# A change to a kernel

A Trainium2 kernel in raw Bass. Each change is traced through the code before it is run; then its result is given, and at the end why.

## The inputs

From the reference program:

~~~python
kernel_name = 'mk_audio_tower_d4_tok_audfeat512_r4_8f405a'
~~~

The reference program's inputs, by name, type and shape:

~~~text
x: float32 [64, 250, 24]
L0_tok_W: float32 [128, 120]
L0_tok_b: float32 [128]
L0_tok_gamma: float32 [128]
L0_tok_beta: float32 [128]
L0_attn_Lambda_re: float32 [128, 64]
L0_attn_Lambda_im: float32 [128, 64]
L0_attn_P: float32 [128, 64, 2]
L0_attn_B: float32 [128, 64, 2]
L0_attn_C: float32 [128, 64, 2]
L0_attn_D: float32 [128]
L0_attn_log_step: float32 [128]
L0_ffn_W_router: float32 [128, 32]
L0_ffn_b_router: float32 [32]
L0_ffn_W_up: float32 [8, 128, 341]
L0_ffn_b_up: float32 [8, 341]
L0_ffn_W_down: float32 [32, 341, 128]
L0_ffn_b_down: float32 [32, 128]
L1_attn_li_Win: float32 [128, 128]
L1_attn_li_Wrec: float32 [128, 128]
L1_attn_li_tau: float32 [128]
L1_attn_li_b: float32 [128]
L1_attn_li_Wout: float32 [128, 128]
L1_attn_re_Wq: float32 [128, 128]
L1_attn_re_Wk: float32 [128, 128]
L1_attn_re_Wv: float32 [128, 128]
L1_attn_re_Wo: float32 [128, 128]
L1_attn_re_bo: float32 [128]
L1_attn_re_theta: float32 [8]
L1_attn_re_gnw: float32 [128]
L1_attn_re_gnb: float32 [128]
L1_attn_la_Wq: float32 [128, 128]
L1_attn_la_bq: float32 [128]
L1_attn_la_Wk: float32 [128, 128]
L1_attn_la_bk: float32 [128]
L1_attn_la_Wv: float32 [128, 128]
L1_attn_la_bv: float32 [128]
L1_attn_la_Wo: float32 [128, 128]
L1_attn_la_bo: float32 [128]
L1_attn_rt_W1: float32 [32, 128]
L1_attn_rt_b1: float32 [32]
L1_attn_rt_W2: float32 [3, 32]
L1_attn_rt_b2: float32 [3]
L1_attn_fusion_w: float32 [3]
L1_attn_ln_w: float32 [128]
L1_attn_ln_b: float32 [128]
L1_ffn_gate_w: float32 [128, 16]
L1_ffn_w1: float32 [16, 128, 512]
L1_ffn_b1: float32 [16, 512]
L1_ffn_w2: float32 [16, 512, 128]
L1_ffn_b2: float32 [16, 128]
L1_ffn_sw1: float32 [128, 512]
L1_ffn_sb1: float32 [512]
L1_ffn_sw2: float32 [512, 128]
L1_ffn_sb2: float32 [128]
L2_attn_W_slow: float32 [2576, 128]
L2_attn_W_out: float32 [128, 512]
L2_attn_ln_gamma: float32 [128]
L2_attn_ln_beta: float32 [128]
L2_ffn_Wg: float32 [128, 8]
L2_ffn_W1: float32 [8, 128, 256]
L2_ffn_b1: float32 [8, 256]
L2_ffn_W2: float32 [8, 256, 128]
L2_ffn_b2: float32 [8, 128]
L3_attn_pos_emb: float32 [1, 511, 128]
L3_attn_Wq: float32 [128, 128]
L3_attn_bq: float32 [128]
L3_attn_Wk: float32 [128, 128]
L3_attn_bk: float32 [128]
L3_attn_Wv: float32 [128, 128]
L3_attn_bv: float32 [128]
L3_attn_Wp: float32 [128, 128]
L3_attn_bp: float32 [128]
L3_attn_Wo: float32 [128, 128]
L3_attn_bo: float32 [128]
L3_attn_pos_bias_u: float32 [8, 16]
L3_attn_pos_bias_v: float32 [8, 16]
L3_ffn_Wg: float32 [128, 16]
L3_ffn_bg: float32 [16]
L3_ffn_We: float32 [16, 128, 128]
L3_ffn_be: float32 [16, 128]
~~~

## The kernel

This version passes the check below. Parts that the changes do not touch are left out, as marked.

~~~python
import concourse.bass as bass
from concourse import mybir
from contextlib import ExitStack, contextmanager
F32 = mybir.dt.float32
BF16 = mybir.dt.bfloat16
I32 = mybir.dt.int32
U32 = mybir.dt.uint32
ALU = mybir.AluOpType
ACT = mybir.ActivationFunctionType
AX = mybir.AxisListType
B = 64
TIN = 250
DIN = 24
CTX = 5
T = TIN - CTX + 1
# ... lines 16 to 18 left out
NT = N // HT
# ... lines 20 to 26 left out
        self.eng, self.sem, self.n = eng, sem, 0
# ... lines 28 to 41 left out
    def sb(self, name, shape, dt=F32):
        return self.ctx.enter_context(self.nc.sbuf_tensor(f"{self.name}_{name}", shape, dt))
    def ps(self, name, shape, dt=F32):
        return self.ctx.enter_context(self.nc.psum_tensor(f"{self.name}_{name}", shape, dt))
    def sem(self, name):
        s = self.ctx.enter_context(self.nc.semaphore(f"{self.name}_{name}"))
        self.sems.append(s)
        return s
# ... lines 50 to 72 left out
def consts_stage(nc, st, ident):
    ready = st.sem("ident_ready")
    with st.step() as block:
        @block.gpsimd
        def _(pool):
            nc.gpsimd.memset(ident[:], 0.0).then_inc(ready, 1)
            pool.wait_ge(ready, 1)
            nc.gpsimd.affine_select(out=ident[:], in_=ident[:], compare_op=ALU.not_equal, fill=1.0,
                                    base=0, pattern=[[-1, 128]], channel_multiplier=1).then_inc(ready, 1)
# ... lines 82 to 108 left out
        s_sq = st.sem("squared")
        s_var = st.sem("var_ready")
        s_rt = st.sem("root_ready")
        V = nc.vector
# ... lines 113 to 222 left out
def ln_stage(nc, c, name, src, dst, dstT, second=None):
    NG, NB = NT // CT, 5
    with Stage(nc, name) as st:
# ... lines 226 to 238 left out
        s_x = st.sem("x_ready")
        s_tp = st.sem("transposed")
        s_cp = st.sem("xT_ready")
        if second is not None:
            gb = st.sb("gb", [HT, 2, D])
            z = [st.sb(f"z{q}", [HT, CT, D]) for q in range(2)]
            s_z = st.sem("z_ready")
            s_vz = st.sem("z_var_ready")
            s_qz = st.sem("z_root_ready")
        V = nc.vector
# ... lines 249 to 388 left out
def s4_kernel_stage(nc, c, Lre, Lim, P, Bm, C, Dv, log_step, cos, sin, dre, dim, kpad):
    with Stage(nc, "s4k") as st:
# ... lines 391 to 407 left out
        S = st.sb("S", [HT, 2, 2, SN, 8])
# ... lines 409 to 420 left out
        s_sq = st.sem("squared")
        s_sm = st.sem("sums_copied")
        s_out = st.sem("stored")
# ... lines 424 to 543 left out
        with st.step() as block:
            @block.vector
            def _(dve):
# ... lines 547 to 551 left out
                W = [x[:] for x in w]
# ... lines 553 to 590 left out
def s4_conv_stage(nc, c, kpad, H, h_out, xn, xnT):
    NG, NB = NT // CT, 3
    with Stage(nc, "s4c") as st:
        U = st.sb("U", [HT, B, 2, D])
# ... lines 595 to 612 left out
        V = nc.vector
        Uf = U[:].rearrange("p b c d -> p (b c) d")
# ... lines 615 to 697 left out
    with Stage(nc, "lnf") as st:
# ... lines 699 to 710 left out
        s_x = st.sem("x_ready")
# ... lines 712 to 714 left out
        V = nc.vector
# ... lines 716 to 781 left out
def route_stage(nc, c, name, E, cap, xnT, Wr, br, xp, idx_out, cum, ends):
# ... lines 783 to 785 left out
    G = cap // HT
# ... lines 787 to 789 left out
    with Stage(nc, name) as st:
        L = st.sb("L", [HT, TC, E, C])
# ... lines 792 to 801 left out
        before = st.sb("before", [128, 128])
# ... lines 803 to 825 left out
        s_mx = st.sem("max_taken")
        s_ex = st.sem("exp_done")
        s_pr = st.sem("probability")
        s_lg = st.sem("gates_copied")
        s_out = st.sem("stored")
# ... lines 831 to 844 left out
        V = nc.vector
# ... lines 846 to 1003 left out
    G = cap // HT
# ... lines 1005 to 1028 left out
        s_g = [st.pool_sem(f"gathered{k}") for k in range(NX)]
# ... lines 1030 to 1037 left out
        V = nc.vector
# ... lines 1039 to 1149 left out
def shared_stage(nc, c, xnT, sw1, sb1, sw2, sb2, h, h_out, F=512):
# ... lines 1151 to 1153 left out
    with Stage(nc, "shared") as st:
# ... lines 1155 to 1164 left out
        s_x = [st.sem(f"x_loaded{i}") for i in range(NB)]
        s_in = [st.sem(f"h_loaded{i}") for i in range(NB)]
        s_out = [st.sem(f"stored{i}") for i in range(NB)]
# ... lines 1168 to 1247 left out
NH = 8
# ... lines 1249 to 1260 left out
        s_out = st.sem("stored")
# ... lines 1262 to 1284 left out
        S = st.sb("S", [D, B, T])
# ... lines 1286 to 1309 left out
        s_out = st.sem("stored")
        V = nc.vector
# ... lines 1312 to 1408 left out
def mix_weights_stage(nc, c, xnT, W1, b1, W2, b2, fusion, wgt):
    R = D // 4
    with Stage(nc, "mixw") as st:
# ... lines 1412 to 1426 left out
        s_x = st.sem("ready")
        s_act = st.sem("act")
        s_out = st.sem("stored")
        V = nc.vector
        with st.step() as block:
            @block.sync
            def _(sp):
# ... lines 1434 to 1438 left out
                xv = xnT.rearrange("p (b t) -> p b t", b=B)
# ... lines 1440 to 1479 left out
    P = nc.gpsimd
# ... lines 1481 to 1483 left out
        own(P.affine_select(out=v, in_=v, compare_op=ALU.is_ge, fill=0.0, base=0, pattern=[[-HD, NH], [0, wd]], channel_multiplier=1))
        own(P.affine_select(out=v, in_=v, compare_op=ALU.is_ge, fill=0.0, base=HD - 1, pattern=[[HD, NH], [0, wd]], channel_multiplier=-1))
PARTS = (slice(0, 112), slice(112, HT))
def retention_stage(nc, c, xnT, liqT, wt, vecs, theta, wgt, h, h_out):
    G = 16
    HW_ = HD + 1
    KX = D + NH
    with Stage(nc, "ret") as st:
        WOUT, RQ, RK, RV, RO, LQ, LK, LV, LO = range(9)
# ... lines 1493 to 1510 left out
        bc = st.sb("bc", [HT, G, D])
        bt = st.sb("bt", [HT, G, D])
        QM = st.sb("QM", [D, 2, T])
        KT = st.sb("KT", [D, T])
# ... lines 1515 to 1525 left out
        mx = [st.sb(f"mx{k}", [HT, 2, NH]) for k in range(2)]
# ... lines 1527 to 1542 left out
        s_x = [st.sem(f"loaded{k}") for k in range(2)]
        s_lq = st.sem("liquid_loaded")
        s_hb = st.sem("h_loaded")
        s_g = st.sem("product_done")
        s_da = st.sem("act_read")
        s_dd = st.sem("dve_read")
        s_mx = st.sem("max_ready")
        s_ex = st.sem("exp_done")
# ... lines 1551 to 1554 left out
        s_sq = st.sem("squared")
# ... lines 1556 to 1563 left out
        s_out = st.sem("stored")
        V, P = nc.vector, nc.gpsimd
# ... lines 1566 to 1625 left out
        order = [("Q", 0), ("V", 0), ("L", 0)]
# ... lines 1627 to 1637 left out
        with nc.Fori(0, B // G) as i, st.step() as block:
# ... lines 1639 to 1654 left out
            def _(pe):
                def mm(o_, l, r, first=True, last=True):
                    return nc.tensor.matmul(o_, l, r, start=first, stop=last)
                def free(*job):
                    n = at[job]
                    if n >= 4:
                        if on_act[n - 4]:
                            pe.wait_ge(s_da, act_upto(*order[n - 4]))
                        else:
                            pe.wait_ge(s_dd, dve_upto(*order[n - 4]))
                    return ring[n % 4]
# ... lines 1666 to 1731 left out
                def outs(j):
                    p = free("O", j)
                    pe.wait_ge(s_li, j + 1)
                    pe.wait_ge(s_da, act_upto("X", j))
# ... lines 1736 to 1762 left out
            def _(dve):
                own = Chain(dve, s_own)
                full = [D, 2, T]
                def projected(j):
# ... lines 1767 to 1769 left out
                    V.tensor_copy(KT[:], p[:, 1, 0:T]).then_inc(s_dd, 1)
# ... lines 1771 to 1788 left out
                    V.tensor_tensor(sv, slot("S", j, q)[0:HT, :, 0:2 * wd].rearrange("p b (a s) -> p b a s", a=2),
                                    dm[:, f, None, None, 0:wd].to_broadcast([HT, 2, 2, wd]), ALU.mult).then_inc(s_dd, 1)
# ... lines 1791 to 1795 left out
                def maxed(j, f):
                    m = mx[j % 2][:, f, :]
                    own(V.tensor_reduce(m, sc[j % 2][f][:], AX.X, ALU.max))
                    V.tensor_scalar(m, m, -1.0, None, ALU.mult).then_inc(s_mx, 1)
# ... lines 1800 to 1813 left out
                def centred(j):
# ... lines 1815 to 1821 left out
                    V.tensor_tensor(co[:], pv[:, :, :, 0:HD], mu[:].unsqueeze(3).to_broadcast([HT, 2, NH, HD]), ALU.subtract).then_inc(s_dd, 1)
# ... lines 1823 to 1836 left out
                def fused(j):
# ... lines 1838 to 1841 left out
                    V.tensor_tensor(fu[j % 2][:], p[0:HT, 0, 0:2 * D].rearrange("p (f d) -> p f d", f=2),
                                    bc[:, j, None, :].to_broadcast([HT, 2, D]), ALU.add).then_inc(s_dd, 1)
# ... lines 1844 to 1851 left out
                def added(j):
# ... lines 1853 to 1856 left out
                    for f in range(2):
                        V.scalar_tensor_tensor(fu[j % 2][:, f, :], fu[j % 2][:, f, :], mv[j % 2][:, f, 0:1], wv[:, 0, :],
                                               ALU.subtract, ALU.mult).then_inc(s_own, 1)
# ... lines 1860 to 1865 left out
                for j in range(G + 2):
                    front, mid, tail = j < G, 1 <= j <= G, j >= 2
# ... lines 1868 to 1898 left out
            def _(pool):
# ... lines 1900 to 1904 left out
                P.tensor_tensor(bc[:], bc[:], bt[:], ALU.add).then_inc(s_bc, 1)
# ... lines 1906 to 1908 left out
            def _(act):
                def exped(j, f):
                    act.wait_ge(s_mx, 2 * j + f + 1)
# ... lines 1912 to 1914 left out
                    ins.then_inc(s_ex, 1)
# ... lines 1916 to 1925 left out
                def turned(j, q):
# ... lines 1927 to 1933 left out
                    nc.scalar.activation(dst, src, ACT.Copy).then_inc(s_da, 1)
                def squared(j):
# ... lines 1936 to 1946 left out
                def turned_out(j):
                    p = slot("X", j)
                    act.wait_ge(s_g, at["X", j] + 1)
                    for k in range(2):
                        ins = nc.scalar.activation(oT[:, k].rearrange("p f t -> p (f t)"), p[:, k, 0:T], ACT.Copy, scale=mw[:, j, 1 + k:2 + k])
                    ins.then_inc(s_da, 1)
                elu_parts(0)
                for j in range(G + 2):
# ... lines 1955 to 1959 left out
                    if 1 <= j <= G:
                        squared(j - 1)
# ... lines 1962 to 1969 left out
FH = 8
FD = 64
SL = B
PROJ = FH * (5 * FD + 2)
KW = FH * FD
def slow_weights_stage(nc, c, W, dst, Wout, dst_out):
    NR = 5 * KW // 128
    with Stage(nc, "slow") as st:
# ... lines 1978 to 1981 left out
        tp = [st.ps(f"tp{i}", [D, 4, 128]) for i in range(2)]
# ... lines 1983 to 1985 left out
        s_out = st.sem("stored")
        HR = 5 * FD + 2
        src_kind = [0, 1, 3, 2, 4]
        with st.step() as block:
            @block.sync
            def _(sp):
                for n in range(NR):
                    kind, hp = divmod(n, 4)
                    for a in range(2):
                        r = (2 * hp + a) * HR + src_kind[kind] * FD
                        sp.dma_start(w[a * FD:(a + 1) * FD, n, :], W[r:r + FD, :]).then_inc(s_in, 16)
                for hd in range(FH):
                    r = hd * HR + 5 * FD
                    sp.dma_start(w[2 * hd:2 * hd + 2, NR, :], W[r:r + 2, :]).then_inc(s_in, 16)
                sp.dma_start(wo[:], Wout.rearrange("o (c k) -> o c k", c=4)).then_inc(s_in, 16)
                sp.wait_ge(s_cp, NR + 5)
                sp.dma_start(dst[:, 0:5 * KW], wt[:, 0:NR, :].rearrange("p n k -> p (n k)")).then_inc(s_out, 16)
                sp.dma_start(dst[:, 5 * KW:PROJ], wt[:, NR, 0:2 * FH]).then_inc(s_out, 16)
# ... lines 2004 to 2006 left out
            def _(pe):
                pe.wait_ge(s_in, 16 * (2 * NR + FH + 1))
                for n in range(NR + 5):
# ... lines 2010 to 2013 left out
                    elif n == NR:
                        ins = nc.tensor.transpose(tp[n % 2][:, 0, 0:2 * FH], w[0:2 * FH, n, :], c.ident[0:2 * FH, 0:2 * FH])
                    else:
                        ins = nc.tensor.transpose(tp[n % 2][:, 0, :], wo[:, n - NR - 1, :], c.ident[:])
                    ins.then_inc(s_tp, 1)
            @block.vector
            def _(dve):
                for n in range(NR + 5):
                    dve.wait_ge(s_tp, n + 1)
                    if n < NR:
                        ins = nc.vector.tensor_copy(wt[:, n, :], tp[n % 2][:, 0, :])
                    elif n == NR:
                        ins = nc.vector.tensor_copy(wt[:, n, 0:2 * FH], tp[n % 2][:, 0, 0:2 * FH])
                    else:
                        ins = nc.vector.tensor_copy(wot[:, n - NR - 1, :], tp[n % 2][:, 0, :])
                    ins.then_inc(s_cp, 1)
def delta_stage(nc, c, xT, wslow, kr, ur, zz):
    with Stage(nc, "delta") as st:
        X = st.sb("X", [D, SL, T])
        W = st.sb("W", [D, PROJ])
        xc = st.sb("xc", [D, 2, SL])
        QK = st.sb("QK", [128, 5, KW])
        sb_ = st.sb("sb", [128, FH, 2])
        mx = st.sb("mx", [128, 3 * FH])
        sm = st.sb("sm", [128, 3 * FH])
        KT = st.sb("KT", [128, 12, 128])
        maskL = st.sb("maskL", [128, 128])
# ... lines 2041 to 2057 stand in the diff
        s_g = st.sem("product_done")
        s_e = st.sem("product_copied")
        s_m = st.sem("product_masked")
        s_be = st.sem("beta_ready")
        s_mx = st.sem("max_ready")
        s_sh = st.sem("shifted")
        s_ex = st.sem("exp_done")
# ... lines 2065 to 2233 stand in the diff
                                r = slice((1 + kk) * FH, (2 + kk) * FH)
                                V.tensor_tensor(sm[:, r], sm[:, r], sb_[:, :, kk], ALU.mult).then_inc(s_own, 1)
                            own.n += 2
                            dve.wait_ge(s_own, own.n)
                            V.tensor_copy(sm[:, 0:1], sm[:, 0:1]).then_inc(s_sm, 1)
# ... lines 2239 to 2270 stand in the diff
                xv = xT.rearrange("p (b t) -> p b t", b=B)
                for k in range(8):
                    sp.dma_start(X[:, 8 * k:8 * k + 8, :], xv[:, 8 * k:8 * k + 8, :]).then_inc(s_w, 16)
                sp.dma_start(W[:], wslow[:, :]).then_inc(s_w, 16)
                sp.wait_ge(s_w, 16 * 9)
            @block.gpsimd
            def _(pool):
                own = Chain(pool, s_own)
                own(nc.gpsimd.memset(maskZ[:], 1.0))
                own(nc.gpsimd.memset(maskZ[0:64, 64:128], 0.0))
                own(nc.gpsimd.memset(maskZ[64:128, 0:64], 0.0))
                own(nc.gpsimd.affine_select(out=maskU[:], in_=maskZ[:], compare_op=ALU.is_gt, fill=0.0, base=0,
                                            pattern=[[1, 128]], channel_multiplier=-1))
                own(nc.gpsimd.affine_select(out=maskL[:], in_=maskZ[:], compare_op=ALU.is_gt, fill=0.0, base=0,
                                            pattern=[[-1, 128]], channel_multiplier=1))
                own(nc.gpsimd.affine_select(out=maskZ[:], in_=maskZ[:], compare_op=ALU.is_ge, fill=0.0, base=0,
                                            pattern=[[1, 128]], channel_multiplier=-1))
# ... lines 2288 to 2300 stand in the diff
    GROUPS = ((0, 62), (62, 61))
    TG = 62
    CP = 2 * TG
    WQ = 16 * 34
    with Stage(nc, "recur") as st:
        K = [st.sb(f"K{a}", [CP, SL, FD]) for a in range(2)]
        U = [st.sb(f"U{a}", [128, TG, FD]) for a in range(2)]
        Hh = [st.sb(f"H{a}", [CP, SL, FD]) for a in range(2)]
        pr = [st.sb(f"pr{a}", [CP, SL, FD]) for a in range(2)]
        W = [st.sb(f"W{a}", [128, 4 * WQ]) for a in range(2)]
        par = st.sb("par", [128, 2])
        e = [st.sb(f"e{a}", [CP, FD]) for a in range(2)]
        w = [st.sb(f"w{a}", [CP, SL, 2]) for a in range(2)]
        dot = [st.sb(f"dot{a}", [CP, SL]) for a in range(2)]
        mx = [st.sb(f"mx{a}", [CP, 1]) for a in range(2)]
        rs = [st.sb(f"rs{a}", [CP, 1]) for a in range(2)]
        ri = [st.sb(f"ri{a}", [CP, 1]) for a in range(2)]
        wT = [st.ps(f"wT{a}", [128, 512]) for a in range(2)]
        acc = [st.ps(f"acc{a}", [128, 512]) for a in range(2)]
        s_in = [st.sem(f"loaded{k}") for k in range(NL)]
        s_own = [st.sem(f"own{a}") for a in range(2)]
        s_dot = [st.sem(f"dots{a}") for a in range(2)]
        s_tr = [st.sem(f"turned{a}") for a in range(2)]
        s_dg = [st.sem(f"spread{a}") for a in range(2)]
        s_sum = [st.sem(f"summed{a}") for a in range(2)]
        s_mx = [st.sem(f"max{a}") for a in range(2)]
        s_ex = [st.sem(f"exp{a}") for a in range(2)]
        s_out = st.sem("stored")
        V = nc.vector
        with st.step() as block:
            @block.vector
            def _(dve):
                for a in range(2):
                    V.memset(W[a][:], 0.0).then_inc(s_own[0], 1)
                V.tensor_reduce(par[:], c.ident[:].rearrange("p (s h) -> p h s", h=2), AX.X, ALU.add).then_inc(s_own[0], 1)
                dve.wait_ge(s_own[0], 3)
        with nc.Fori(0, FH // 2) as i, nc.Fori(0, 2) as half, st.step() as block:
            @block.sync
            def _(sp):
                chains = lambda t, a: t[i, bass.ds(half * HT + GROUPS[a][0], GROUPS[a][1])].rearrange("t h s d -> (t h) s d")
                for k in range(NL):
                    r = slice(k * SC, (k + 1) * SC)
                    for a, (t0, tg) in enumerate(GROUPS):
                        for p in (slice(0, 112), slice(112, 2 * tg)):
                            sp.dma_start(K[a][p, r, :], chains(kr, a)[p, r, :]).then_inc(s_in[k], 16)
                            sp.dma_start(Hh[a][p, r, :], chains(zz, a)[p, r, :]).then_inc(s_in[k], 16)
                        sp.dma_start(U[a][2 * SC * k:2 * SC * (k + 1), 0:tg, :],
                                     ur[i].rearrange("s h t d -> (s h) t d")[2 * SC * k:2 * SC * (k + 1), bass.ds(half * HT + t0, tg), :]).then_inc(s_in[k], 16)
                for k in range(NL):
                    r = slice(k * SC, (k + 1) * SC)
                    for a, (t0, tg) in enumerate(GROUPS):
                        sp.wait_ge(s_mx[a], (k + 1) * SC)
                        for p in (slice(0, 112), slice(112, 2 * tg)):
                            sp.dma_start(hs[i].rearrange("s t h d -> (t h) s d")[bass.ds(half * (2 * HT) + 2 * t0 + p.start, p.stop - p.start), r, :],
# ... lines 2355 to 2357 left out
            def _(act):
                def spread(a, t):
                    n, tg = t + 1, GROUPS[a][1]
                    act.wait_ge(s_tr[a], n)
                    nc.scalar.activation(W[a][0:2 * n, 0:34 * TG].rearrange("p (m x) -> p m x", x=34)[:, 0:tg, 0:2],
                                         wT[a][0:2 * n, 0:2 * tg].rearrange("p (m h) -> p m h", h=2), ACT.Copy).then_inc(s_dg[a], 1)
                def exped(a, t):
                    cp = 2 * GROUPS[a][1]
                    act.wait_ge(s_mx[a], t + 1)
                    nc.scalar.activation(e[a][0:cp], Hh[a][0:cp, t, :], ACT.Exp, bias=mx[a][0:cp, 0:1],
                                         accum_out=rs[a][0:cp, 0:1]).then_inc(s_ex[a], 1)
# ... lines 2369 to 2376 left out
            def _(pe):
                for t in range(SL):
                    n = t + 1
                    for a, (t0, tg) in enumerate(GROUPS):
# ... lines 2381 to 2387 left out
                        for j in range(16):
                            for q in range(4):
                                m = 16 * q + j
                                if m < tg:
                                    ins = nc.tensor.matmul(acc[a][32 * q:32 * q + 32, 0:FD], W[a][0:2 * n, WQ * q + 32 * j:WQ * q + 32 * j + 32],
                                                           U[a][0:2 * n, m, :], start=(j == 0), stop=(j == 15 or m + 1 == tg))
                        ins.then_inc(s_sum[a], 1)
            @block.vector
            def _(dve):
                own = [Chain(dve, s_own[a]) for a in range(2)]
                def dots(a, t):
                    n, cp = t + 1, 2 * GROUPS[a][1]
                    if t:
                        dve.wait_ge(s_ex[a], t)
                    V.tensor_tensor(pr[a][0:cp, 0:n, :], K[a][0:cp, 0:n, :], e[a][0:cp, None, :].to_broadcast([cp, n, FD]), ALU.mult).then_inc(s_own[a], 1)
# ... lines 2403 to 2410 left out
                def finish(a, t):
# ... lines 2412 to 2414 left out
                    V.tensor_reduce(mx[a][0:cp], Hh[a][0:cp, t, :], AX.X, ALU.max, negate=True).then_inc(s_mx[a], 1)
# ... lines 2416 to 2427 left out
def delta_out_stage(nc, c, hs, wout, xn, h, h_out):
    NG, NB = B // 2, 3
    EDGE = (slice(0, 112), slice(112, HT))
    with Stage(nc, "dout") as st:
# ... lines 2432 to 2441 left out
        s_out = [st.sem(f"stored{q}") for q in range(NB)]
# ... lines 2443 to 2454 left out
        with st.step() as block:
# ... lines 2456 to 2502 left out
            def _(act):
                for n in range(4 * NG):
# ... lines 2505 to 2507 left out
                    nc.scalar.activation(tT[n % 2][:], tp[n % 4][:, :, 0:HT], ACT.Copy).then_inc(s_cp, 1)
# ... lines 2509 to 2525 left out
def choice_stage(nc, c, xn, xnT, Wg, W1, b1, W2, b2, h, h_out):
    NQ, NB = NT // CT, 4
    NP, NL = B // 2, 3
    EDGE = (slice(0, 112), slice(112, HT))
    with Stage(nc, "choice") as st:
        L = st.sb("L", [HT, 2, B, CE])
# ... lines 2532 to 2549 left out
        P = [st.sb(f"P{i}", [HT, 2, 2, CE, CS]) for i in range(2)]
# ... lines 2551 to 2555 left out
        gp = [st.ps(f"gp{i}", [128, 512]) for i in range(2)]
# ... lines 2557 to 2562 left out
        s_x = [st.sem(f"x_loaded{i}") for i in range(NL)]
        s_h = [st.sem(f"h_loaded{i}") for i in range(NL)]
        s_out = [st.sem(f"stored{i}") for i in range(NL)]
# ... lines 2566 to 2569 left out
        s_mx = st.sem("max_taken")
        s_ex = st.sem("exp_done")
# ... lines 2572 to 2577 left out
        s_g = st.sem("gathered")
# ... lines 2579 to 2587 left out
        V = nc.vector
        with st.step() as block:
            @block.sync
            def _(sp):
# ... lines 2592 to 2597 left out
                for k in range(2):
# ... lines 2599 to 2601 left out
                    sp.dma_start(bd[k * CS:(k + 1) * CS, :, :], bass.AP(b2.tensor, k * D, [[0, CS], [2 * D, CE // 2], [1, D]])).then_inc(s_we, 16)
# ... lines 2603 to 2685 left out
        with st.step() as block:
# ... lines 2687 to 2705 left out
            def _(pe):
# ... lines 2707 to 2758 left out
                for i in range(NP):
                    more = i + 1 < NP
# ... lines 2761 to 2833 left out
RP = 2 * T - 1
WB = T + HT - 1
def position_stage(nc, c, pos, Wp, bp, pT):
    with Stage(nc, "pos") as st:
# ... lines 2838 to 2846 left out
        s_x = st.sem("ready")
        s_out = st.sem("stored")
# ... lines 2849 to 2872 left out
def relative_stage(nc, c, xnT, pT, Wq, bq, Wk, bk, Wv, bv, Wo, bo, pu, pv_, scr, h, h_out):
    SCALE = HD ** -0.5
    G = 8
# ... lines 2876 to 2878 left out
    with Stage(nc, "rel") as st:
# ... lines 2880 to 2888 left out
        xc = st.sb("xc", [D, G, T])
# ... lines 2890 to 2892 left out
        KT = st.sb("KT", [D, T])
# ... lines 2894 to 2897 left out
        mx = [st.sb(f"mx{k}", [HT, 2, NH]) for k in range(2)]
# ... lines 2899 to 2907 left out
        s_g = st.sem("product_done")
# ... lines 2909 to 2913 left out
        s_mx = st.sem("max_ready")
        s_ex = st.sem("exp_done")
        s_hx = st.sem("h_biased")
        s_out = st.sem("stored")
        V = nc.vector
# ... lines 2919 to 2955 left out
        def step_of(new, cur):
# ... lines 2957 to 2959 left out
            order = proj(0)
# ... lines 2961 to 2975 left out
            with st.step() as block:
# ... lines 2977 to 3012 left out
                def _(pe):
                    def mm(o_, l, r, first=True, last=True):
                        return nc.tensor.matmul(o_, l, r, start=first, stop=last)
                    def free(*job):
                        n = at[job]
                        if n >= 4:
                            if on_act[n - 4]:
                                pe.wait_ge(s_da, act_upto(*order[n - 4]))
                            else:
                                pe.wait_ge(s_dd, dve_upto(*order[n - 4]))
                        return ring[n % 4]
# ... lines 3024 to 3124 left out
                            V.tensor_tensor(Vp[j % 2][:], slot("V", j)[0:HT, 0, 0:2 * D].rearrange("p (f d) -> p f d", f=2).unsqueeze(2).to_broadcast(four),
                                            mk[:, None, :, :].to_broadcast(four), ALU.mult).then_inc(s_dd, 1)
# ... lines 3127 to 3132 left out
                        V.tensor_tensor(sv, sv, slot("S", j, q)[0:HT, :, 0:2 * T], ALU.add).then_inc(s_dd, 1)
# ... lines 3134 to 3208 left out
def last_stage(nc, c, Wg, bg, We, be, h, out):
# ... lines 3210 to 3213 left out
    with Stage(nc, "last") as st:
# ... lines 3215 to 3224 left out
        be_ = st.sb("be", [E, D])
# ... lines 3226 to 3244 left out
        s_x = st.sem("x_ready")
# ... lines 3246 to 3248 left out
        s_z = st.sem("gate_ready")
        s_act = st.sem("exp_done")
        s_hx = st.sem("choice_wide")
        s_g = [st.pool_sem(f"gathered{k}") for k in range(8)]
        s_dn = st.sem("expert_done")
        s_y = st.sem("y_ready")
        s_out = st.sem("stored")
        V = nc.vector
# ... lines 3257 to 3407 left out
def build_audio_tower(nc, a, out):
    scratch = lambda name, *shape, dt=F32: nc.dram_tensor(name, list(shape), dt).ap()
# ... lines 3410 to 3416 left out
    kr, zz = (scratch(n, FH // 2, T, 2, SL, FD) for n in ("kr", "zz"))
    ur, hs = scratch("ur", FH // 2, SL, 2, T, FD), scratch("hs", FH // 2, SL, T, 2, FD)
    pT, scr = scratch("pT", D, RP + 1), scratch("scr", 2 * B, HT, NH, WB)
    of = lambda layer: (lambda *names: [a[f"{layer}_{n}"] for n in names])
    with Stage(nc, "const") as st:
# ... lines 3422 to 3426 left out
        with Stage(nc, "front") as st:
# ... lines 3428 to 3430 left out
            cum, ends = scratch("cum", 32 * NT, HT), scratch("ends", 32 * NT)
# ... lines 3432 to 3483 left out
~~~

## The check

Each version is built for the chip and then run in the instruction-level simulator with its race detector on. The run must end, and the outputs must be finite and agree with the reference within bounds. A version can fail by a data race, a semaphore race, a deadlock, NaN or inf, wrong values, a read of memory that it has not written, or a refusal by the build. The simulator fills memory that was never written with NaN and refuses most reads of bytes that still belong to an earlier tile. The race detector takes semaphore waits and drains, with what follows from them, as order. Queue order serves between TensorE's matmuls and transposes, except in the row-tile case below; on another engine it does not order a compute instruction's write after an earlier compute instruction's read, whatever the distance. It also counts as data races, when nothing orders them, two engines on one PSUM bank and 32-partition quadrant, reads included; two matmuls from different row tiles of one tiling mode into one bank and quadrant; and two Pool instructions in which different Q7 cores both read or both write the same 16 partitions, the cores being counted from each operand's start partition. A wait on an engine's compute instruction covers its earlier compute instructions. Most reads of SBUF or PSUM bytes last written under another tensor's name are refused, padding included.

## Change 1, to the kernel above

~~~diff
--- before.py
+++ after.py
@@ -2041,17 +2041,17 @@
         maskU = st.sb("maskU", [128, 128])
         maskZ = st.sb("maskZ", [128, 128])
         half_mask = [st.sb(f"hm{what}", [128, FD]) for what in "ULZ"]
-        lvl = [(st.sb(f"B{k}{g}{p}", [128, 4, 2, FD]), st.sb(f"U{k}{g}{p}", [128, 4, FD]))
-               for p in range(2) for k in range(2) for g in range(2)]
-        first = lambda k, g: lvl[2 * k + g]
-        later = lambda k, l: lvl[4 + 2 * k + l % 2]
+        first = [[st.sb(f"B{k}{g}", [128, 4, 3, FD]) for g in range(2)] for k in range(2)]
+        later = [[st.sb(f"B{k}l{x}", [128, 4, 3, FD]) for x in range(3)] for k in range(2)]
+        level = lambda k, g, l: first[k][g] if l == 0 else later[k][(1, 0, 1, 2)[l - 1]]
         P = [st.sb(f"P{k}", [128, 4, FD]) for k in range(2)]
-        az = [st.sb(f"az{g}", [128, 4, FD]) for g in range(2)]
+        az = [[st.sb(f"az{q}{g}", [128, 4, FD]) for g in range(2)] for q in range(2)]
         Uf = st.sb("Uf", [128, 4, 2, FD])
         Z = st.sb("Z", [128, 4, 2, FD])
         gp = [st.ps(f"gp{i}", [128, 512]) for i in range(2)]
-        pR = [[st.ps(f"pR{k}{p}", [128, 8, FD]) for p in range(2)] for k in range(2)]
-        pS = [st.ps(f"pS{k}", [128, 4, 2, FD]) for k in range(2)]
+        pT = [st.ps(f"pT{k}", [128, 8, FD]) for k in range(2)]
+        pM = [st.ps(f"pM{k}", [128, 4, 2, FD]) for k in range(2)]
+        pS = [st.ps(f"pS{k}", [128, 8, FD]) for k in range(2)]
         s_w = st.sem("weights")
         s_own = st.sem("own")
         s_x = st.sem("x_ready")
@@ -2065,169 +2065,232 @@
         s_sm = st.sem("scale_ready")
         s_k = st.sem("keys_ready")
         s_v = st.sem("values_ready")
-        s_R = [st.sem(f"applied{k}") for k in range(2)]
-        s_S = [st.sem(f"squared{k}") for k in range(2)]
+        s_S = [st.sem(f"squared_applied{k}") for k in range(2)]
+        s_T = [st.sem(f"tail{k}") for k in range(2)]
+        s_dt = [st.sem(f"tail_read{k}") for k in range(2)]
         s_dv = [st.sem(f"applied_read{k}") for k in range(2)]
         s_ac = [st.sem(f"squared_read{k}") for k in range(2)]
         s_z = st.sem("z_read")
         s_out = st.sem("stored")
         s_out2 = st.sem("keys_stored")
         V = nc.vector
-        SQ = 4
-        LV = SQ + 3
-        slots = [(g, l, k) for g in range(2) for l in range(LV) for k in range(2)]
+        SQ, TL = 4, 3
         HALF = [slice(0, 64), slice(64, 128)]
+        NH_, NM, NG_, NE, NV = 2 * SQ, 10, 15, 9, 4
         PROJ_AT = {0: 0, 1: 1, 2: 2, 3: 3, 4: 4, 5: 5}
         TURN_AT = {16: 0, 17: 1, 18: 2}
         GRAM_AT = {19: 0, 20: 1, 21: 2, 22: 3, 23: 4, 24: 5}
         PROJ_READ = {s + 1: j for s, j in PROJ_AT.items()}
         TURN_READ = {s + 1: j for s, j in TURN_AT.items()}
         MASK_AT = {s + 1: j for s, j in GRAM_AT.items() if j < 5}
-        MASK_AT[len(slots) - 1] = 5
+        MASK_AT[27] = 5
         MAX_AT, EXP_AT, SUM_AT = 5, 9, 12
         VAL_AT = {7: (0, 0), 8: (1, 0), 16: (0, 1), 17: (1, 1)}
-        def step_of(new, old, done):
+        MASKED = [2, 4, 5, 7, 9, 10]
+        def entries(pairs):
+            order = []
+            for G in range(2 * pairs):
+                for x in range(SQ):
+                    for k in range(2):
+                        order.append((G // 2, 14 * (G % 2) + len(order) % 14, ("head", G, x, k)))
+                        if x < TL:
+                            order.append((G // 2, 14 * (G % 2) + len(order) % 14, ("tail", G - 1, x, k) if G else None))
+            for x in range(TL):
+                for k in range(2):
+                    order.append((pairs, 28, ("tail", 2 * pairs - 1, x, k)))
+            return order
+        def step_of(base, solves, preps):
+            work = entries(solves) if solves else [(0, n, None) for n in range(28)]
             with st.step() as block:
-                solve, prep = old is not None, new is not None
                 @block.tensor
                 def _(pe):
                     def mm(o, l, r):
                         return nc.tensor.matmul(o, l, r, start=True, stop=True)
-                    def free(n):
+                    def head(G, l, k):
+                        j, g = divmod(G, 2)
+                        now = level(k, g, l)
+                        if l == 0 and j:
+                            pe.wait_ge(s_m, NM * (j - 1) + MASKED[3 * g + k])
+                            pe.wait_ge(s_v, NV * (j - 1) + 2 * g + k + 1)
+                        if SQ * G + l:
+                            pe.wait_ge(s_ac[k], SQ * G + l)
+                            pe.wait_ge(s_dv[k], SQ * G + l)
+                        more = slice(1, 3) if l < SQ - 1 else slice(2, 3)
+                        for a in range(4):
+                            for h in HALF:
+                                mm(pM[k][h, a, more.start - 1:2, :], now[h, a, 0, :], now[h, a, more, :])
+                            for x, h in enumerate(HALF):
+                                ins = mm(pS[k][HALF[1 - x], a, :], now[h, a, 1, :], now[h, a, 0, :])
+                        ins.then_inc(s_S[k], 1)
+                    def tail(G, m, k):
+                        now = level(k, G % 2, SQ)
+                        if m == 0:
+                            pe.wait_ge(s_ac[k], SQ * (G + 1))
+                            pe.wait_ge(s_dv[k], SQ * (G + 1))
+                            if G and k == 0:
+                                pe.wait_ge(s_z, G)
+                        if TL * G + m:
+                            pe.wait_ge(s_dt[k], TL * G + m)
+                        for a in range(4):
+                            for h in HALF:
+                                ins = mm(pT[k][h, a, :], now[h, a, 0, :], P[k][h, a, :] if m else now[h, a, 2, :])
+                        ins.then_inc(s_T[k], 1)
+                    def outer(G):
+                        j, g = divmod(G, 2)
+                        if j:
+                            pe.wait_ge(s_m, NM * (j - 1) + MASKED[3 * g + 2])
+                        pe.wait_ge(s_dt[0], TL * (G + 1))
+                        for a in range(4):
+                            for h in HALF:
+                                ins = mm(pT[0][h, a, :], az[j % 2][g][h, a, :], P[0][h, a, :])
+                        ins.then_inc(s_T[0], 1)
+                    def free(p, n):
                         if n >= 11:
-                            pe.wait_ge(s_m, [2, 4, 5, 7, 9, 10][n - 11])
+                            pe.wait_ge(s_m, NM * p + MASKED[n - 11])
                         elif n >= 2:
-                            pe.wait_ge(s_e, n - 1)
+                            pe.wait_ge(s_e, NE * p + n - 1)
+                        elif p:
+                            pe.wait_ge(s_m, NM * p)
                     xv = xc[:].rearrange("p a s -> p (a s)")
                     kt = lambda kind, hd: KT[FD * (hd % 2):FD * (hd % 2) + FD, 4 * kind + hd // 2, :]
-                    for n, (g, l, k) in enumerate(slots):
-                        if solve:
-                            now, u = first(k, g) if l == 0 else later(k, min(l, SQ))
-                            if g or l:
-                                pe.wait_ge(s_ac[k], SQ * g + min(l, SQ))
-                            if l < SQ:
-                                for a in range(4):
-                                    for h in HALF:
-                                        ins = mm(pS[k][h, a, 0, :], now[h, a, 1, :], now[h, a, 0, :])
-                                        if l < SQ - 1:
-                                            ins = mm(pS[k][h, a, 1, :], now[h, a, 0, :], now[h, a, 1, :])
-                                ins.then_inc(s_S[k], 1)
-                            if g or l:
-                                pe.wait_ge(s_dv[k], LV * g + l)
-                            if g and l == 0 and k == 0:
-                                pe.wait_ge(s_z, 1)
-                            for a in range(4):
-                                for h in HALF:
-                                    ins = mm(pR[k][l % 2][h, a, :], now[h, a, 0, :], (u if l <= SQ else P[k])[h, a, :])
-                            ins.then_inc(s_R[k], 1)
-                            if l == LV - 1 and k == 1:
-                                pe.wait_ge(s_dv[0], LV * (g + 1))
-                                for a in range(4):
-                                    for h in HALF:
-                                        ins = mm(pR[0][LV % 2][h, a, :], az[g][h, a, :], P[0][h, a, :])
-                                ins.then_inc(s_R[0], 1)
-                        if not prep:
+                    for p, n, job in work:
+                        if job is not None:
+                            kind, G, x, k = job
+                            (head if kind == "head" else tail)(G, x, k)
+                            if kind == "head" and x == SQ - 1 and k == 0 and G:
+                                outer(G - 1)
+                            if n == 28 and x == TL - 1 and k == 1:
+                                outer(G)
+                        if p >= preps:
                             continue
                         if n in PROJ_AT:
                             j = PROJ_AT[n]
-                            free(j)
+                            free(p, j)
+                            b = (NG_ * p + j) % 2
                             if j == 0:
-                                pe.wait_ge(s_x, 1)
-                                mm(gp[0][:, 0:2 * FH], xv, W[:, 5 * KW:PROJ]).then_inc(s_g, 1)
+                                pe.wait_ge(s_x, p + 1)
+                                mm(gp[b][:, 0:2 * FH], xv, W[:, 5 * KW:PROJ]).then_inc(s_g, 1)
                             else:
-                                mm(gp[j % 2][:], xv, W[:, (j - 1) * KW:j * KW]).then_inc(s_g, 1)
+                                mm(gp[b][:], xv, W[:, (j - 1) * KW:j * KW]).then_inc(s_g, 1)
                         if n in TURN_AT:
                             j = TURN_AT[n]
-                            free(6 + j)
+                            free(p, 6 + j)
                             if j == 0:
-                                pe.wait_ge(s_k, 1)
+                                pe.wait_ge(s_k, p + 1)
                             for m in range(4):
-                                ins = nc.tensor.transpose(gp[j % 2][:, m * 128:(m + 1) * 128],
+                                ins = nc.tensor.transpose(gp[(NG_ * p + 6 + j) % 2][:, m * 128:(m + 1) * 128],
                                                           QK[:, j, m * 128:(m + 1) * 128], c.ident[:])
                             ins.then_inc(s_g, 1)
                         if n in GRAM_AT:
                             j = GRAM_AT[n]
-                            free(9 + j)
+                            free(p, 9 + j)
                             if j == 0:
-                                pe.wait_ge(s_e, 9)
+                                pe.wait_ge(s_e, NE * p + 9)
                             g, kind = divmod(j, 3)
                             for a in range(4):
                                 hd = 2 * a + g
                                 for h in HALF:
-                                    ins = mm(gp[(9 + j) % 2][h, a * FD:(a + 1) * FD], kt((1, 2, 1)[kind], hd)[:, h], kt((1, 2, 0)[kind], hd)[:, h])
+                                    ins = mm(gp[(NG_ * p + 9 + j) % 2][h, a * FD:(a + 1) * FD], kt((1, 2, 1)[kind], hd)[:, h], kt((1, 2, 0)[kind], hd)[:, h])
                             ins.then_inc(s_g, 1)
                 @block.scalar
                 def _(act):
-                    for n, (g, l, k) in enumerate(slots):
-                        if solve and l < SQ:
-                            act.wait_ge(s_S[k], SQ * g + l + 1)
-                            m = 2 if l < SQ - 1 else 1
-                            nc.scalar.activation(later(k, l + 1)[0][:, :, 0:m, :], pS[k][:, :, 0:m, :], ACT.Copy).then_inc(s_ac[k], 1)
-                        if not prep:
+                    for p, n, job in work:
+                        if job is not None and job[0] == "head":
+                            kind, G, l, k = job
+                            act.wait_ge(s_S[k], SQ * G + l + 1)
+                            new = level(k, G % 2, l + 1)
+                            for x, h in enumerate(HALF):
+                                ins = nc.scalar.activation(new[h, :, 0, :], pS[k][HALF[1 - x], 0:4, :], ACT.Copy)
+                            if l < SQ - 1:
+                                act.wait_ge(s_dv[k], SQ * G + l + 1)
+                                ins = nc.scalar.activation(new[:, :, 1, :], pM[k][:, :, 0, :], ACT.Copy)
+                            ins.then_inc(s_ac[k], 1)
+                        if p >= preps:
                             continue
                         if n in PROJ_READ:
                             j = PROJ_READ[n]
-                            act.wait_ge(s_g, j + 1)
+                            b = (NG_ * p + j) % 2
+                            act.wait_ge(s_g, NG_ * p + j + 1)
                             if j == 0:
-                                nc.scalar.activation(sb_[:].rearrange("p h a -> p (h a)"), gp[0][:, 0:2 * FH],
+                                if p:
+                                    act.wait_ge(s_v, NV * p)
+                                    act.wait_ge(s_out2, 64 * p)
+                                nc.scalar.activation(sb_[:].rearrange("p h a -> p (h a)"), gp[b][:, 0:2 * FH],
                                                      ACT.Sigmoid).then_inc(s_e, 1)
                             else:
-                                nc.scalar.activation(QK[:, j - 1, :], gp[j % 2][:], ACT.Copy).then_inc(s_e, 1)
+                                nc.scalar.activation(QK[:, j - 1, :], gp[b][:], ACT.Copy).then_inc(s_e, 1)
                             if j == 5:
                                 nc.scalar.activation(sb_[:], sb_[:], ACT.Sqrt).then_inc(s_be, 1)
                         if n == EXP_AT:
-                            act.wait_ge(s_sh, 1)
+                            act.wait_ge(s_sh, p + 1)
                             nc.scalar.activation(QK[:, 0:3, :], QK[:, 0:3, :], ACT.Exp).then_inc(s_ex, 1)
                         if n in TURN_READ:
                             j = TURN_READ[n]
-                            act.wait_ge(s_g, 7 + j)
-                            nc.scalar.activation(KT[:, 4 * j:4 * j + 4, :], gp[j % 2][:].rearrange("p (a s) -> p a s", a=4),
+                            act.wait_ge(s_g, NG_ * p + 7 + j)
+                            nc.scalar.activation(KT[:, 4 * j:4 * j + 4, :], gp[(NG_ * p + 6 + j) % 2][:].rearrange("p (a s) -> p a s", a=4),
                                                  ACT.Copy).then_inc(s_e, 1)
                 qk = QK[:, 0:3, :].rearrange("p k (h d) -> p (k h) d", d=FD)
                 wide_of = lambda t: t[:].unsqueeze(2).to_broadcast([128, 3 * FH, FD])
                 @block.gpsimd
                 def _(pool):
-                    if not prep:
-                        return
-                    pool.wait_ge(s_mx, 1)
-                    nc.gpsimd.tensor_tensor(qk, qk, wide_of(mx), ALU.subtract).then_inc(s_sh, 1)
-                    pool.wait_ge(s_sm, 1)
-                    nc.gpsimd.tensor_tensor(qk, qk, wide_of(sm), ALU.mult).then_inc(s_k, 1)
+                    for p in range(preps):
+                        pool.wait_ge(s_mx, p + 1)
+                        nc.gpsimd.tensor_tensor(qk, qk, wide_of(mx), ALU.subtract).then_inc(s_sh, 1)
+                        pool.wait_ge(s_sm, p + 1)
+                        nc.gpsimd.tensor_tensor(qk, qk, wide_of(sm), ALU.mult).then_inc(s_k, 1)
                 @block.vector
                 def _(dve):
                     own = Chain(dve, s_own)
-                    if prep:
-                        V.tensor_copy(xc[:].rearrange("p a s -> p s a"), X[:, :, bass.ds(2 * new, 2)]).then_inc(s_x, 1)
-                    for n, (g, l, k) in enumerate(slots):
-                        if solve:
-                            u = (first(k, g) if l == 0 else later(k, min(l, SQ)))[1]
-                            dve.wait_ge(s_R[k], (LV + 1 - k) * g + l + 1)
-                            if l < SQ:
-                                V.tensor_tensor(later(k, l + 1)[1][:], u[:], pR[k][l % 2][:, 0:4, :],
-                                                ALU.subtract if l == 0 else ALU.add).then_inc(s_dv[k], 1)
-                            else:
-                                if k and l == LV - 1 and g == 0 and done is not None:
-                                    dve.wait_ge(s_out, 128)
-                                o = Uf[:, :, g, :] if k and l == LV - 1 else P[k][:]
-                                V.tensor_tensor(o, u[:], pR[k][l % 2][:, 0:4, :], ALU.add).then_inc(s_dv[k], 1)
-                            if l == LV - 1 and k == 1:
-                                dve.wait_ge(s_R[0], (LV + 1) * (g + 1))
-                                V.tensor_copy(Z[:, :, g, :], pR[0][LV % 2][:, 0:4, :]).then_inc(s_z, 1)
-                        if not prep:
+                    def read_head(G, l, k):
+                        u = level(k, G % 2, l)[:, :, 2, :]
+                        dve.wait_ge(s_S[k], SQ * G + l + 1)
+                        if l == SQ - 1 and G:
+                            dve.wait_ge(s_dt[k], TL * G)
+                        if SQ * G + l:
+                            dve.wait_ge(s_dv[k], SQ * G + l)
+                        V.tensor_tensor(level(k, G % 2, l + 1)[:, :, 2, :], u, pM[k][:, :, 1, :], ALU.subtract if l == 0 else ALU.add).then_inc(s_dv[k], 1)
+                    def read_tail(G, m, k):
+                        j, g = divmod(G, 2)
+                        u = level(k, g, SQ)[:, :, 2, :]
+                        dve.wait_ge(s_T[k], (TL + 1 - k) * G + m + 1)
+                        ends = k and m == TL - 1
+                        if ends and j:
+                            dve.wait_ge(s_out, 128 * j)
+                        o = Uf[:, :, g, :] if ends else P[k][:]
+                        V.tensor_tensor(o, u, pT[k][:, 0:4, :], ALU.add).then_inc(s_dt[k], 1)
+                    def read_outer(G):
+                        dve.wait_ge(s_T[0], (TL + 1) * (G + 1))
+                        if G >= 2:
+                            dve.wait_ge(s_out, 128 * (G // 2))
+                        V.tensor_copy(Z[:, :, G % 2, :], pT[0][:, 0:4, :]).then_inc(s_z, 1)
+                    for p, n, job in work:
+                        if n == 0 and p < preps:
+                            V.tensor_copy(xc[:].rearrange("p a s -> p s a"), X[:, :, bass.ds(2 * (base + p), 2)] if solves == 0 else
+                                          X[:, :, bass.ds(2 * (base + p) + 2, 2)]).then_inc(s_x, 1)
+                        if job is not None:
+                            kind, G, x, k = job
+                            (read_head if kind == "head" else read_tail)(G, x, k)
+                            if kind == "head" and x == SQ - 1 and k == 1 and G:
+                                read_outer(G - 1)
+                            if n == 28 and x == TL - 1 and k == 1:
+                                read_outer(G)
+                        if p >= preps:
                             continue
                         if n == MAX_AT:
-                            dve.wait_ge(s_e, 4)
+                            dve.wait_ge(s_e, NE * p + 4)
                             V.tensor_reduce(mx[:], qk, AX.X, ALU.max).then_inc(s_mx, 1)
                         if n in VAL_AT:
                             vk, vg = VAL_AT[n]
-                            dve.wait_ge(s_e, 6)
-                            dve.wait_ge(s_be, 1)
+                            dve.wait_ge(s_e, NE * p + 6)
+                            dve.wait_ge(s_be, p + 1)
+                            if solves:
+                                dve.wait_ge(s_dv[vk], SQ * (2 * p + vg) + 1)
                             vv = QK[:, 3 + vk, :].rearrange("p (a g d) -> p g a d", a=4, g=2)[:, vg]
                             be = sb_[:, :, vk].rearrange("p (a g) -> p g a", g=2)[:, vg].unsqueeze(2)
-                            V.tensor_tensor(first(vk, vg)[1][:], vv, be.to_broadcast([128, 4, FD]),
+                            V.tensor_tensor(level(vk, vg, 0)[:, :, 2, :], vv, be.to_broadcast([128, 4, FD]),
                                             ALU.mult).then_inc(s_v, 1)
                         if n == SUM_AT:
-                            dve.wait_ge(s_ex, 1)
+                            dve.wait_ge(s_ex, p + 1)
                             own(V.tensor_reduce(sm[:], qk, AX.X, ALU.add))
                             own(V.reciprocal(sm[:], sm[:]))
                             for kk in range(2):
@@ -2239,32 +2302,40 @@
                         if n in MASK_AT:
                             j = MASK_AT[n]
                             gg, kind = divmod(j, 3)
-                            dve.wait_ge(s_g, 10 + j)
-                            G = gp[(9 + j) % 2][:, 0:4 * FD].rearrange("p (a s) -> p a s", a=4)
+                            dve.wait_ge(s_g, NG_ * p + 10 + j)
+                            G = gp[(NG_ * p + 9 + j) % 2][:, 0:4 * FD].rearrange("p (a s) -> p a s", a=4)
                             bc = lambda m: half_mask[m][:, None, :].to_broadcast([128, 4, FD])
                             if kind < 2:
                                 for m in range(2):
-                                    V.tensor_tensor(first(kind, gg)[0][:, :, m, :], G, bc(m), ALU.mult).then_inc(s_m, 1)
+                                    V.tensor_tensor(level(kind, gg, 0)[:, :, m, :], G, bc(m), ALU.mult).then_inc(s_m, 1)
                             else:
-                                V.tensor_tensor(az[gg][:], G, bc(2), ALU.mult).then_inc(s_m, 1)
+                                V.tensor_tensor(az[(p + (solves > 0)) % 2][gg][:], G, bc(2), ALU.mult).then_inc(s_m, 1)
                 @block.sync
                 def _(sp):
                     by_chain = lambda t, j, h: t.rearrange("f (n a) g s d -> n a s f g d", a=2)[j, h]
                     by_step = lambda t, j, h: t.rearrange("f s g (n a) d -> n a s f g d", a=2)[j, h]
-                    if done is not None:
+                    def results(j):
+                        sp.wait_ge(s_z, 2 * j + 2)
                         for h in range(2):
                             for g in range(2):
-                                sp.dma_start(by_step(ur, done, h)[:, :, g], Uf[HALF[h], :, g, :]).then_inc(s_out, 16)
-                                sp.dma_start(by_chain(zz, done, h)[:, :, g], Z[HALF[h], :, g, :]).then_inc(s_out, 16)
-                    if prep:
-                        sp.wait_ge(s_k, 1)
+                                sp.dma_start(by_step(ur, base + j, h)[:, :, g], Uf[HALF[h], :, g, :]).then_inc(s_out, 16)
+                                sp.dma_start(by_chain(zz, base + j, h)[:, :, g], Z[HALF[h], :, g, :]).then_inc(s_out, 16)
+                    def keys(p):
+                        sp.wait_ge(s_k, p + 1)
                         for h in range(2):
                             for g in range(2):
-                                sp.dma_start(by_chain(kr, new, h)[:, :, g],
+                                sp.dma_start(by_chain(kr, base + p + (solves > 0), h)[:, :, g],
                                              QK[HALF[h], 2, :].rearrange("p (a g d) -> p a g d", a=4, g=2)[:, :, g]).then_inc(s_out2, 16)
-                        sp.wait_ge(s_out2, 64)
-                    if done is not None:
-                        sp.wait_ge(s_out, 128)
+                    for p in range(max(solves, preps)):
+                        if p:
+                            results(p - 1)
+                        if p < preps:
+                            keys(p)
+                    if solves:
+                        results(solves - 1)
+                        sp.wait_ge(s_out, 128 * solves)
+                    if preps:
+                        sp.wait_ge(s_out2, 64 * preps)
         with st.step() as block:
             @block.sync
             def _(sp):
@@ -2288,13 +2359,11 @@
                 for m, full in enumerate((maskU, maskL, maskZ)):
                     for h in HALF:
                         own(nc.gpsimd.tensor_copy(half_mask[m][h, :], full[h, h]))
-        NP = T // 2
-        step_of(0, None, None)
-        step_of(1, 0, None)
-        with nc.Fori(0, NP - 2) as i:
-            step_of(i + 2, i + 1, i)
-        step_of(None, NP - 1, NP - 2)
-        step_of(None, None, NP - 1)
+        NP, US_ = T // 2, 6
+        step_of(0, 0, 1)
+        with nc.Fori(0, NP // US_) as i:
+            step_of(US_ * i, US_, US_)
+        step_of(NP // US_ * US_, NP % US_, NP % US_ - 1)
 def recur_stage(nc, c, kr, ur, zz, hs):
     SC = 16
     NL = SL // SC
~~~

### Trace

1. The diff, hunk by hunk.
 - Buffers: `lvl` pairs become `first[k][g]` (4 tiles) and `later[k][x]` (6 tiles), each [128,4,3,FD] with planes 0 = B, 1 = its transpose, 2 = U. `az` doubles by parity. PSUM `pR`(4), `pS`(2) become `pT`(2), `pM`(2), `pS`(2), beside `gp`(2).
 - Semaphores: `s_R` goes; `s_S` now counts heads; `s_T`, `s_dt` serve tails.
 - Schedule: `entries` and `step_of(base, solves, preps)` pipeline six pairs in one block.
 - PE: `head`, `tail`, `outer`, `free`; ACT: two copies per head; Pool loops over p; DVE: `read_head`, `read_tail`, `read_outer`; SP: `results`, `keys`.
 - Driver: `step_of(0,0,1)`, a Fori of NP//6, then a remainder.

2. Space. PSUM: each [128,8,64] or [128,4,2,64] fp32 tile is 2048 bytes, one bank; gp 2 + pT 2 + pM 2 + pS 2 = 8 banks. SBUF: old level tiles were 8*(2048+1024) = 24576 bytes; new ones are 10*3072 = 30720, plus two more az at 1024 each: growth 8192. X is 64*246*4 = 62976, W (8*322 = 2576)*4 = 10304, QK 10240, KT 6144, masks 1536+768, P 2048, az 4096, Uf and Z 4096: about 133 KiB, far below 208 KiB.

3. Driver counts. T = 250-5+1 = 246, NP = 123, US_ = 6: 20 trips cover pairs 0..119; the remainder is base 120, solves 3, preps 2. Preps in a loop trip at p prepare pair base+p+1, so trip i leaves pair 6i+6 ready. Remainder preps 121 and 122. Slice `2*(base+p)+2` at most 2*(114+5)+2 = 240, then 244: inside T.

4. Parity across blocks. Prep writes `az[(p+1)%2]`, and solve j reads `az[j%2]`. Prep p feeds solve p+1: matches. The last prep p=5 writes az[0], which the next trip's j=0 reads. The first block writes p=0, solves 0: az[0]. Consistent, since 6 is even.

5. Slot order in `entries`. Per G: 4 heads × 2 k = 8, tails 3×2 = 6, so 14 entries, and `len(order) % 14` walks 0..13; G odd adds 14. Each p has n 0..27, once each. At G=0 tails are None but still appended. After the loop, six n=28 entries with p = pairs, which is ≥ preps, so no prep falls there. Order within x: head k0, tail k0, head k1, tail k1; at x=3 head k0, head k1.

6. Head matmuls. For each a, both h: `pM[k][h,a,more.start-1:2,:]` = now0ᵀ·now[more]. For l<3, more = 1:3 and output planes 0:2; rhs [64,2,64], N = 128. For l=3, more = 2:3, output plane 1. Plane 0 gets B0ᵀB1 and plane 1 B0ᵀU. The old code's pS plane 1 was mm(now0, now1), plane 0 mm(now1, now0): the same algebra. Then `pS[k][HALF[1-x],a,:]` = now1ᵀ·now0 with contraction rows in half h and output in the other half.

7. Row tiles in one bank: is there a conflict? Matmuls from rows 0–63 write pM partitions 0–63, and rows 64–127 write 64–127: different quadrants. In pS, row tile 0 writes 64–127, row tile 64 writes 0–63: each quadrant sees one row tile. `start=True` clears only the bits of its quadrants, and nothing accumulates. The off-diagonal tile is legal since the row comes from the operand start and the column from the output start, both 0/64. The purpose is clear: the diagonal and off-diagonal array tiles run together.

8. ACT copies: `new[h,:,0,:]` from `pS[k][HALF[1-x],0:4,:]`. Input partitions 64–127 go to output 0–63. The half holds the product for h, so the data lands where it should. A start partition that differs between input and output on ACT with 64 lanes is ordinary; the Trainium skill's quadrant text concerns VectorE inputs. The kernel elsewhere copies `full[h,h]` on Pool without shifting, so no printed precedent is taken from there. No skill rule forbids it.

9. pM bank shared by ACT and DVE. ACT waits `s_S`, copies pS, then `act.wait_ge(s_dv[k], SQ*G+l+1)` before reading pM plane 0, so DVE's read of pM plane 1 is done. At l=3 ACT leaves pM alone. Closed by that wait. The next head waits both `s_ac[k]` and `s_dv[k]` at SQ*G+l, so both readers are done before PE writes pM/pS. s_ac's increment sits on the last ACT copy; the earlier ones are covered since a wait on an engine's compute instruction covers its earlier compute instructions.

10. Level buffers. level(k,g,1)=later[1], 2=later[0], 3=later[1], 4=later[2]. Head l=2 reads later[0] and writes later[1], read by PE head l=1. ACT's write at l=2 waits s_S ≥ SQ*G+3, which follows head l=1's matmuls. DVE writes plane 2 of later[1] at l=2; its earlier reader is DVE read_head l=1 (u), and `dve.wait_ge(s_dv[k], SQ*G+l)` closes it, with PE reads covered by s_S. For G+1, l=0 writes later[1]: last read at l=3 (PE head, DVE u). DVE waits s_dv ≥ 4(G+1), PE via s_S. ACT's write of plane 0,1: only PE reads them. Good.
 later[2] at l=3 of G+1: plane 2 is read by read_tail of G and PE tail m=0; the wait `s_dt[k] ≥ TL*(G+1)` closes both for plane 2. ACT writes plane 0 of later[2] with wait s_S ≥ 4G+4 only. Does that cover PE's tails of G−1, which read plane 0? In PE order, tails (G-1, x=0..2) precede head (G, x=3); a wait on the head's matmul covers earlier TensorE instructions. Closed.

11. Tail. m=0 waits s_ac, s_dv ≥ 4(G+1), then s_dt ≥ 3G for pT and P. pT[0] also holds outer(G-1); its reader read_outer raises s_z. Tail(G,0,0) waits `s_z ≥ G`. Outer(G−1) is emitted after head(G,3,0); tail(G,0,0) comes in the next G's x=0. Fine. For k=1, pT[1] has no outer. s_T[0] counts 4 per G, s_T[1] 3: `(TL+1-k)*G+m+1` fits. In tails m≥1 rhs is P[k], written by the DVE with s_dt; waited. DVE overwriting P at m: PE's tail m read it, s_T waited. P[0] last written at m=2 read by outer; the next write of P[0] at (G+1, 0, 0) waits s_T[0] ≥ 4(G+1)+1, after outer. Is u read own-engine? u is later[2]; `s_dv` for its write: the DVE waits s_T, whose tail PE waited s_dv. Transitive order holds.

12. Uf and Z. Uf[g] is written at read_tail(G, 2, 1); `ends and j` waits s_out ≥ 128j. results(j-1) issues 8 DMAs = 128. For g=0 of pair j, all 8 must be out. results(j-1) waits `s_z ≥ 2j`: read_outer(2j-1) occurs at head (2j, 3, 1). read_tail(2j,2,1) happens during G=2j+1. No cycle. s_z ≥ 2j implies the DVE's earlier Uf write too. For Z, read_outer(G≥2) waits 128*(G//2). Is the count of s_out unambiguous? The DMAs of results(j) come after s_z ≥ 2j+2, which follows the waits, so 128j is met only by complete batches.

13. SP deadlock test: loop p: `results(p-1)` then `keys(p)`. keys(p) waits s_k p+1, prep p. ACT's j==0 at p waits s_out2 ≥ 64p, from keys(p-1), at n=1 of p. SP order: keys(0), results(0), keys(1)... keys(1) is issued after results(0), which waits s_z 2; that arises at head(2,3,1) read, i.e. p=1, n≈13. ACT at p=2, n=1 needs keys(1): issued by then. read_tail(2,2,1), at G=3, needs results(0). No cycle. Remainder: solves 3, preps 2: results(1) at p=2, then results(2). Good.
 Does the wait guard QK plane 2? QK index 2 is written at j=3 after j=0's wait. sb_ guarded by s_v.

14. first tiles. DVE masks write level(kind,gg,0) planes 0,1 for pair p+1 while solve p used them. MASK_AT: n=20..24, and j=5 at 27. Reader: PE head(2p+g,0,k). For g=0, read at n=0..2. For g=1 (G=2p+1), n=14,16. Writes j=3 at 23, j=4 at 24. The DVE's mask waits s_g for gram j (GRAM_AT 22, 23) which sits on PE after head(2p+1,0,·) at n 14/16: covered. az: gg=0 at n=22 writes az[(p+1)%2], last read by outer(2p-1) and outer(2p-2), for pair p-1, emitted in p at n≈12: before gram j=2 at 21. For j=5: az[..][1], outer(2p-1), at head(2p,3,0) n=12: before. Good.
 Plane 2: VAL_AT n=7,8 (g=0), 16,17 (g=1) waits `s_dv[vk] ≥ SQ*(2p+vg)+1`: DVE read_head(2p+vg,0,vk) done, whose s_S covers PE. In DVE order is that read before? g=0: n=0/2 <7; g=1: n=14, 16; k=1 head at 14+2=16, val (0,1) at 16 with k=0 read at 14; k=1 val at 17. Fine.

15. Are PE's waits for first right? `l==0 and j`: s_m ≥ 10(j-1)+MASKED[3g+k], s_v ≥ 4(j-1)+2g+k+1. Masks per prep: 2,4,5,7,9,10; s_v order (0,0),(1,0),(0,1),(1,1). Match. Last mask n=27 of p precedes outer(2j+1), which waits 10(j-1)+10.

16. gp ring: NG_=15 per pair, odd, so the parity alternates as (15p+j)%2. free(p,0) and free(p,1): n<2 and p → s_m ≥ 10p, covering the previous pair's items 13 and 14. Free n≥2 waits s_e ≥ 9p+n-1, item n-2. n=11..14 waits MASKED[n-11], item n-2 = 9+.. Right. s_g counts: item j at 15p+j+1; turn 15p+7+j; gram 15p+10+j. s_e per pair is 6+3 = 9. s_g is incremented by PE in order.
 PE deadlock: free(p,0) at n=0 needs mask j=5 of p-1 at DVE n=27, before any DVE wait on p's. DVE at 27 reads after read of entry n=27, whose jobs precede. DVE at n=0 of p does xc copy: prior readers of xc are PE projections of p-1; is there a DVE wait? DVE waited s_g for gram j=5 of p-1, later in PE order: covers.
 KT: ACT turn writes for p, prior PE gram reads of p-1: s_g ≥ 15p+7 covers. QK writes by ACT at j=1 of p: prior readers include DVE val (s_v), PE transposes (s_g), Pool/DMA for planes 0..2 (s_k; s_out2). Pool's reading through s_k then PE. sm and mx: DVE `MAX_AT` rewrites mx at n=5, read by Pool subtract; s_e ≥ 9p+4 → ACT → transitively s_g → PE waited s_k p. sm similarly.

17. ACT's `s_dv` wait at head l versus DVE stalls: ACT at n waits DVE read of the same entry; DVE at the same entry waits only PE, earlier ACT, s_out and its own earlier instructions. DVE entry order: MAX_AT 5 waits s_e 4 (ACT n=4: PROJ_READ j=3). VAL_AT at 7 needs s_e 6, j=5 read at n=6; s_be at 6. SUM_AT 12 needs s_ex from ACT n=9, which needs s_sh from MAX at 5. ACT precedes in index, so no cycle. read_outer at DVE head k=1 n=13 needs outer, on PE at 12 with s_dt ≥ 3G: tail(G-1,2,1) at n≤11. Good.

18. Accumulation of `own`: Chain constructed in each block, `own.n += 2` per p; n climbs across p, while semaphores reset per step. The SUM's RAW is inside: `sm` multiply after chain waits. In p=1 `own(V.tensor_reduce(sm…))` increments on from own.n=4; consistent.
 `V.tensor_copy(sm[:,0:1]…)` of p, overwritten in p+1: same engine write-write, the later waits s_ex from ACT after Pool's s_k. Is reset of `first` block: solves 0, n 0..27 work, MASK 27 reached; `s_v` wait skipped by `if solves`. `results` skipped. Fine.

19. Instruction volume, the Fori body: per engine large but static; PE ~ 6*2*(4*8*2+...) unrolled. The Trainium skill states no body limit. `bass.ds(2*(base+p)+2, 2)` with base = US_*i is register arithmetic of the kind the earlier `2*new` used; DRAM index `by_chain(kr, base+p+1,h)` on `[j,h]` likewise.

20. Race check on the shifted ACT writes: `pS[k]` banks are read by ACT only; PE's next write waits s_ac. pT is read by DVE only: outer waits `s_dt[0] ≥ TL*(G+1)`, tail k=1 waits s_dt[1]. Unwritten reads: pM plane 0 at l=3 not read; pS 0:4 written wholly by four a.

21. Weighing: every reuse examined closes. The riskiest new access is ACT's read of `pM` plane 0 beside DVE's, closed by `act.wait_ge(s_dv[k], SQ * G + l + 1)`; next, the partition-crossing ACT copy and the unrolled body, which no stated rule forbids. A pass is forecast.

Verdict before the run: it passes the check (chance of passing: 77 in 100).

### Result

The version passed the check. It also gave the right result on a Trainium2 chip.

## Why change 1 passed

A near version failed with a data race:

~~~text
PsumBankConflict: PSUM bank conflict (core 0): Activation READ(delta_pM0) and the earlier DVE READ(delta_pM0) both use PSUM bank 4, partitions 0-31, and nothing orders them: the earlier instruction is DVE instruction #7378 and engine Activation is only synchronized with DVE instructions through #7376.
Prior Instruction I-31074 : DVE TensorTensor wait:S[delta_squared_applied0]>=1 out=[dt.float32@delta_B0l1_set+128:[[768, 128], [192, 4], [1, 64]]] in=[dt.float32@delta_B00_set+128:[[768, 128], [192, 4], [1, 64]], dt.float32@delta_pM0_set+64:[[512, 128], [128, 4], [1, 64]]] op=AluOpType.subtract  update:S[delta_applied_read0]++1
[cut]
~~~

From that version to this one:

~~~diff
--- before.py
+++ after.py
@@ -2203,4 +2203,5 @@
                                 ins = nc.scalar.activation(new[h, :, 0, :], pS[k][HALF[1 - x], 0:4, :], ACT.Copy)
                             if l < SQ - 1:
+                                act.wait_ge(s_dv[k], SQ * G + l + 1)
                                 ins = nc.scalar.activation(new[:, :, 1, :], pM[k][:, :, 0, :], ACT.Copy)
                             ins.then_inc(s_ac[k], 1)
~~~

The easiest place to break is the new bank `pM[k]`. `head` puts the next square in plane 0 and the applied product in plane 1 of the same 2 KiB bank. ACT reads plane 0 and DVE reads plane 1, both released by the same `s_S[k]`. That semaphore orders each reader after PE only, not the readers against each other.

The order comes from `act.wait_ge(s_dv[k], SQ * G + l + 1)`. DVE increments `s_dv[k]` on the `tensor_tensor` that reads plane 1, so ACT starts on plane 0 afterwards. At l = 3 ACT skips `pM`. The next head waits on both `s_ac[k]` and `s_dv[k]` before PE rewrites the bank.

The near version lacked that one wait. Its message names `Activation READ(delta_pM0)` against DVE instruction #7378, with ACT synchronized only through #7376. The printed DVE instruction waits on `squared_applied0`, reads `delta_pM0_set+64` and updates `applied_read0`, the semaphore the added line waits for.

The rule is in the check's text, the message and the Trainium skill's PSUM page: two engines on one bank and quadrant conflict, reads included. That page reports ScalarE-read with VectorE-read raising the collision on trn2; the near version on a chip is not run. Before the change the solve's banks held no such pair: `pS` was read by ACT alone and `pR` by DVE alone.

The trace in hindsight. The forecast was right. Step 9 decided it, and step 21 named the same access and line.

False steps:
- Step 1, "ACT: two copies per head": ACT makes three for l < 3, two from `pS` and one from `pM`, and two only at l = 3.
- Step 2, "about 133 KiB": its listed terms sum to 132928 bytes, about 130 KiB.
- Step 14, "outer(2p-1) and outer(2p-2) ... emitted in p at n≈12": `outer(2p-2)` follows `head(2p-1,3,0)`, in p-1 at n = 26; still before the gram.
- Step 17, "tail(G-1,2,1) at n≤11": `outer(G-1)` waits `s_dt[0]`, so tail (G-1,2,0), n = 9.
- Step 18, "`s_v` wait skipped by `if solves`": that line guards the `s_dv[vk]` wait.

Step 18 rested on the left-out `Chain` and `step`. Steps 8 and 19 guessed on partition-shifted ACT copies and body size; the simulator and chip results settle both for this kernel.

To carry over. When a change packs two products with different reading engines into one PSUM bank, check that one reader waits on the other's semaphore; a shared wait on the matmul does not order two reads of the same bank and quadrant.
